# A change to a kernel

A Trainium2 kernel in raw Bass. Each change is traced through the code before it is run; then its result is given, and at the end why.

## The inputs

From the reference program:

~~~python
kernel_name = 'mk_sandwich_d1_jaxref_r4_9a8496'
~~~

The reference program's inputs, by name, type and shape:

~~~text
L0_attn_u: float32 [2, 2048, 256]
L0_attn_in_proj_w: float32 [1024, 256]
L0_attn_out_proj_w: float32 [256, 512]
L0_attn_fwd_conv_w: float32 [512, 1, 4]
L0_attn_fwd_conv_b: float32 [512]
L0_attn_fwd_x_proj_w: float32 [96, 512]
L0_attn_fwd_dt_w: float32 [512, 64]
L0_attn_fwd_dt_b: float32 [512]
L0_attn_fwd_A_log: float32 [512, 16]
L0_attn_fwd_D: float32 [512]
L0_attn_bwd_conv_w: float32 [512, 1, 4]
L0_attn_bwd_conv_b: float32 [512]
L0_attn_bwd_x_proj_w: float32 [96, 512]
L0_attn_bwd_dt_w: float32 [512, 64]
L0_attn_bwd_dt_b: float32 [512]
L0_attn_bwd_A_log: float32 [512, 16]
L0_attn_bwd_D: float32 [512]
L0_ffn_ln1_g: float32 [256]
L0_ffn_ln1_b: float32 [256]
L0_ffn_Wqkv: float32 [256, 768]
L0_ffn_Wproj: float32 [256, 256]
L0_ffn_ln2_g: float32 [256]
L0_ffn_ln2_b: float32 [256]
L0_ffn_Wgate: float32 [256, 8]
L0_ffn_W1: float32 [8, 256, 1024]
L0_ffn_b1: float32 [8, 1024]
L0_ffn_W2: float32 [8, 1024, 256]
L0_ffn_b2: float32 [8, 256]
~~~

## The kernel

This version passes the check below. Parts that the changes do not touch are left out, as marked.

~~~python
from contextlib import ExitStack
import concourse.bass as bass
from concourse import mybir
ACT = mybir.ActivationFunctionType
ALU = mybir.AluOpType
AX_X = mybir.AxisListType.X
F32 = mybir.dt.float32
BF16 = mybir.dt.bfloat16
I32 = mybir.dt.int32
U32 = mybir.dt.uint32
P = 128
B, L, D = 2, 2048, 256
# ... lines 13 to 15 left out
NS = 16
TAPS = 4
HALO = TAPS - 1
RANK = 64
# ... lines 20 to 88 left out
def hold(eng, k):
    eng.sem_inc(k["passed"], 1)
# ... lines 91 to 94 left out
def project_inputs(nc, k, u, in_wT, xin, sz):
    with Stage(nc, "proj") as s:
# ... lines 97 to 147 left out
        def _(dve):
            dve.sem_inc(xn_done, 2)
            dve.sem_inc(x_out, 2 * DT)
            dve.sem_inc(stored_x[0], 16)
            dve.sem_inc(stored_x[1], 16)
# ... lines 153 to 178 left out
        def _(act):
            act.sem_inc(z_out, 2 * DT)
            act.sem_inc(stored_z[0], 16)
            act.sem_inc(stored_z[1], 16)
# ... lines 183 to 197 left out
        def _(pe):
            pe.sem_inc(turned, 2)
# ... lines 200 to 222 left out
def scan_channels(nc, k, xin, y, convw, convb, xpw_dt, xpw_bc, dtw, dtb, alog, dskip):
    with Stage(nc, "scan") as s:
# ... lines 225 to 232 left out
        an = s.sb("an", [P, 2, DT, NS])
# ... lines 234 to 236 left out
        pick = s.sb("pick", [96, 2, NS, P], BF16)
# ... lines 238 to 253 left out
        state = s.sb("state", [P, 2, NS, DT])
# ... lines 255 to 259 left out
        (loaded_w, diags, a_raw, a_ready, conv_mm, conv_out, bc_mm, rk_mm, bc_out, rk_out, bc_h, bc_r1,
         bc_m1, bc_ok, dt_mm, dt_relu, e_ok, u_ok, d_ok, ln_ok, s_ok, dt_ok, front_ok,
         b_mm, c_mm, c_copied, da_ok, dbx_ok, h_ok, hc_ok, acc_ok, y_out, y_stored,
         zeroed, saved, silu_ok, skip_ok, picks) = s.sems(
            "loaded_w", "diags", "a_raw", "a_ready", "conv_mm", "conv_out", "bc_mm", "rk_mm", "bc_out",
            "rk_out", "bc_h", "bc_r1", "bc_m1", "bc_ok", "dt_mm", "dt_relu", "e_ok", "u_ok", "d_ok",
            "ln_ok", "s_ok", "dt_ok", "front_ok", "b_mm", "c_mm", "c_copied", "da_ok", "dbx_ok", "h_ok",
# ... lines 267 to 270 left out
        UNITS = B * NC * 2
# ... lines 272 to 277 left out
        def _(sp):
# ... lines 279 to 288 left out
            for d in range(2):
                sp.wait_ge(conv_out, (UNITS + d) * DT)
                sp.dma_start(xw[d][:, :, :], xinv[0][:, :, 0:C + HALO]).then_inc(loaded_x[d], 16)
        @block.gpsimd
        def _(pool):
            pool.memset(pick[:, :, :, :], 0.0).then_inc(picks, 1)
            for part in range(3):
                pool.wait_ge(picks, part + 1)
                rows = pick[:, :, :, :].rearrange("r w n p -> r (w n) p")
                pool.affine_select(out=rows, in_=rows, compare_op=ALU.not_equal, fill=1.0, base=-32 * part,
                                   pattern=[[-1, 2 * NS], [0, P]], channel_multiplier=1).then_inc(picks, 1)
            pool.sem_inc(hc_ok, 2)
            pool.sem_inc(saved, 2)
            with pool.Fori(0, B) as b:
                pool.wait_ge(saved, b * (2 * NC * NS) + 2)
# ... lines 304 to 307 left out
                with pool.Fori(0, NC) as c:
                    for d in range(2):
                        s0 = ((b * NC + c) * 2 + d) * NS
                        for n in range(NS):
                            pool.wait_ge(h_ok, s0 + n + 3)
                            pool.wait_ge(c_copied, s0 + n + 1)
                            pool.wait_ge(acc_ok, s0 + n + 1)
# ... lines 315 to 321 left out
        def _(act):
# ... lines 323 to 363 left out
            act.sem_inc(conv_out, DT)
# ... lines 365 to 368 left out
            def evacuate(f):
                act.wait_ge(acc_ok, f * NS + 2)
# ... lines 371 to 375 left out
            def decay(d, s0, n):
                act.wait_ge(h_ok, s0 + n + 1)
# ... lines 378 to 380 left out
            def c_rows(s0, n):
                act.wait_ge(c_mm, s0 + n + 1)
                act.wait_ge(hc_ok, s0 + n + 1)
                act.activation(cs[n % 2][:, :], cps[:, :], ACT.Copy).then_inc(c_copied, 1)
            def unit(b, c, d, f):
                s0, o, g = f * NS, 1 - d, f + 1
                for n in range(NS):
                    if n + 1 < NS:
                        decay(d, s0, n + 1)
                    else:
                        act.wait_ge(dt_ok, g + 1)
                        decay(o, s0 + NS, 0)
# ... lines 393 to 396 left out
                    if n + 1 < NS:
                        c_rows(s0, n + 1)
                    else:
                        c_rows(s0 + NS, 0)
# ... lines 401 to 423 left out
            all_units(act, unit)
            evacuate(UNITS)
            store(UNITS)
            act.wait_ge(y_stored, 16 * (UNITS + 2))
        @block.vector
        def _(dve):
            dve.wait_ge(loaded_w, 16 * NW)
            dve.sem_inc(y_stored, 16)
            dve.sem_inc(h_ok, 2)
            dve.tensor_scalar(an[:, :, :, :], an[:, :, :, :], 80.0, None, ALU.min).then_inc(a_raw, 1)
            for d in range(2):
                for m in range(DT):
                    for j in range(TAPS):
                        dve.tensor_scalar(diag[:, d, m, j, :], k["ident"][:, :], cw[:, d, m, j:j + 1], None, ALU.mult)
                    dve.tensor_scalar(ddiag[:, d, m, :], k["ident"][:, :], dk[:, d, m:m + 1], None, ALU.mult)
            dve.memset(acc[:, :, :], 0.0).then_inc(diags, 1)
            dve.wait_ge(a_raw, 2)
            dve.tensor_scalar(an[:, :, :, :], an[:, :, :, :], -1.0, None, ALU.mult).then_inc(a_ready, 1)
            def front_split(d, f):
                dve.wait_ge(bc_out, f + 1)
                sp = split[d]
                dve.tensor_copy(sp[:, :], bc[:, :]).then_inc(bc_h, 1)
                dve.wait_ge(bc_h, f + 1)
                dve.tensor_tensor(bc_r[:, :], bc[:, :], sp[:, :], ALU.subtract).then_inc(bc_r1, 1)
                dve.wait_ge(bc_r1, f + 1)
                dve.tensor_copy(sp[32:64, :], bc_r[32:64, :])
                dve.tensor_copy(bc_m[64:96, :], bc_r[64:96, :]).then_inc(bc_m1, 1)
                dve.wait_ge(bc_m1, f + 1)
                dve.tensor_tensor(sp[64:96, :], bc_r[64:96, :], bc_m[64:96, :], ALU.subtract).then_inc(bc_ok, 1)
            def front_one_plus(f):
                dve.wait_ge(e_ok, f + 1)
                dve.tensor_scalar(uu[:, :, :], ee[:, :, :], 1.0, None, ALU.add).then_inc(u_ok, 1)
                dve.wait_ge(u_ok, f + 1)
                dve.scalar_tensor_tensor(out=ee[:, :, :], in0=uu[:, :, :], scalar=-1.0, in1=ee[:, :, :],
                                         op0=ALU.add, op1=ALU.subtract).then_inc(d_ok, 1)
            def front_softplus(d, f):
                dve.wait_ge(ln_ok, f + 1)
                dve.wait_ge(d_ok, f + 1)
                dve.scalar_tensor_tensor(out=dtx[d][:, :, :], in0=dtx[d][:, :, :], scalar=0.0, in1=ee[:, :, :],
                                         op0=ALU.max, op1=ALU.subtract).then_inc(s_ok, 1)
                dve.wait_ge(s_ok, f + 1)
                dve.tensor_tensor(dt[d][:, :, :], dt[d][:, :, :], dtx[d][:, :, :], ALU.add).then_inc(dt_ok, 1)
                dve.wait_ge(dt_ok, f + 1)
                dve.tensor_tensor(dtx[d][:, :, :], dt[d][:, :, :], xc[d][:, :, :], ALU.mult).then_inc(front_ok, 1)
            def front_all(d, f):
                front_split(d, f)
                front_one_plus(f)
                front_softplus(d, f)
            front_all(0, 0)
            dve.wait_ge(front_ok, 1)
            def inject(d, s0, n):
                dve.wait_ge(h_ok, s0 + n + 1)
                dve.wait_ge(b_mm, s0 + n + 1)
                dve.tensor_tensor(dBx[n % 2][:, :, :], dtx[d][:, :, :],
                                  bps[:, :].unsqueeze(1).broadcast_to([P, DT, C]), ALU.mult).then_inc(dbx_ok, 1)
            def scan(d, s0, n):
                dve.wait_ge(dbx_ok, s0 + n + 1)
                dve.wait_ge(da_ok, s0 + n + 1)
                dve.wait_ge(saved, s0 + n + 1)
                dve.wait_ge(hc_ok, s0 + n + 1)
                r = slice(None) if d == 0 else slice(None, None, -1)
                for m in range(DT):
                    last = dve.tensor_tensor_scan(hh[n % 2][:, m, r], dA[n % 2][:, m, r], dBx[n % 2][:, m, r],
                                                  state[:, d, n, m:m + 1], ALU.mult, ALU.add)
                last.then_inc(h_ok, 1)
            def unit(b, c, d, f):
                s0, o, g = f * NS, 1 - d, f + 1
                dve.wait_ge(zeroed, b + 1)
                for n in range(NS):
                    if n + 1 < NS:
                        inject(d, s0, n + 1)
                    else:
                        dve.wait_ge(front_ok, g + 1)
                        inject(o, s0 + NS, 0)
                    scan(d, s0, n)
                    if n == 8:
                        front_split(o, g)
                    if n == 13:
                        front_one_plus(g)
                    if n == 14:
# ... lines 504 to 509 stand in the diff
            pe.sem_inc(acc_ok, 2)
            pe.wait_ge(diags, 1)
            def front_conv(d, f, nth, taps):
                for m, j in taps:
                    if j == 0:
                        if m == 0:
                            pe.wait_ge(loaded_x[d], nth * 16 + 16)
                        if m >= 2:
                            pe.wait_ge(conv_out, (f + 1) * DT + m - 1)
                        elif not (isinstance(f, int) and f == 0):
                            pe.wait_ge(dt_relu, (f - 1) * DT + m + 3)
                    o = j if d == 0 else HALO - j
                    last = pe.matmul(fr[m % 2][:, :], diag[:, d, m, j, :], xw[d][:, m, o:o + C],
                                     start=j == 0, stop=j == TAPS - 1)
                    if j == TAPS - 1:
                        last.then_inc(conv_mm, 1)
            def front_proj(d, f, steps):
                for which, m in steps:
                    if m == 0 and which == 0:
                        pe.wait_ge(silu_ok, f + 1)
                    rows, w = ((96, wbc), (RANK, wdt))[which]
                    last = pe.matmul(fr[which][0:rows, :], w[:, d, m, :], xc[d][:, m, :], start=m == 0,
                                     stop=m == DT - 1)
                    if m == DT - 1:
                        last.then_inc((bc_mm, rk_mm)[which], 1)
            def front_dt(d, f, m):
                if m == 0:
                    pe.wait_ge(bc_out, f + 1)
                    pe.wait_ge(rk_out, f + 1)
                if m >= 2:
                    pe.wait_ge(dt_relu, f * DT + m - 1)
                pe.matmul(fr[m % 2][:, :], wrk[:, d, m * P:(m + 1) * P], rk[:, :], start=True, stop=True
                          ).then_inc(dt_mm, 1)
            all_taps = [(m, j) for m in range(DT) for j in range(TAPS)]
            all_steps = [(which, m) for which in range(2) for m in range(DT)]
            front_conv(0, 0, 0, all_taps)
            front_proj(0, 0, all_steps)
# ... lines 547 to 555 stand in the diff
                pe.wait_ge(hc_ok, s0 + n + 3)
                for j in range(JT):
                    for m in range(DT):
                        last = pe.matmul(acc[:, j, m * P:(m + 1) * P], hC[n % 2][:, m, j * P:(j + 1) * P],
                                         k["ident"][:, :], start=n == 0 and m == 0, stop=False, is_transpose=True,
                                         skip_group_check=True)
                last.then_inc(acc_ok, 1)
            def skip(d, j):
                for m in range(DT):
                    last = pe.matmul(acc[:, j, m * P:(m + 1) * P], xc[d][:, m, j * P:(j + 1) * P],
                                     ddiag[:, d, m, :], start=False, stop=False, skip_group_check=True)
                if j == JT - 1:
                    last.then_inc(skip_ok, 1)
            late_taps = {1: all_taps[8:11], 2: all_taps[11:14], 3: all_taps[14:16]}
            steps = {5: all_steps[0:3], 6: all_steps[3:6], 7: all_steps[6:8]}
            early_taps = {13: all_taps[0:3], 14: all_taps[3:6], 15: all_taps[6:8]}
            skips = {4: 0, 8: 1, 11: 2, 12: 3}
            def unit(b, c, d, f):
# ... lines 574 to 590 stand in the diff
                    if n in skips:
# ... lines 592 to 599 stand in the diff
    def both(name, lay):
        return np.ascontiguousarray(np.stack([lay(np.asarray(i[f"{d}_{name}"])) for d in ("fwd", "bwd")], 1))
    def vec(a):
        return a.reshape(DT, P).T
    def rows(a):
        return a.T.reshape(DT, P, -1).transpose(1, 0, 2)
    return {
        "convw": both("conv_w", lambda a: rows(a[:, 0, :].T)),
        "convb": both("conv_b", vec),
        "xpw_dt": both("x_proj_w", lambda a: rows(a[:RANK])),
        "xpw_bc": both("x_proj_w", lambda a: rows(np.concatenate([a[RANK:]] * 3))),
        "dtw": both("dt_w", lambda a: a.T),
        "dtb": both("dt_b", vec),
        "alog": both("A_log", lambda a: rows(a.T)),
        "dskip": both("D", vec),
    }
def mix_and_qkv(nc, k, y, sz, u, out_wT, g1, b1, wqkv, rope, x1, xf, qk, va):
    with Stage(nc, "mix") as s:
        yf = [s.sb(f"yf{i}", [P, JT, DI]) for i in range(2)]
        yb = [s.sb(f"yb{i}", [P, JT, DI]) for i in range(2)]
        z = [s.sb(f"z{i}", [P, JT, DI]) for i in range(2)]
        ut = [s.sb(f"ut{i}", [P, JT, D]) for i in range(2)]
        tab = s.sb("tab", [P, 2, NC, JT, 2, HD // 2])
        gated = s.sb("gated", [P, JT, DI])
        gT = s.sb("gT", [P, DT, C])
        wo = s.sb("wo", [P, DT, D])
        wq = s.sb("wq", [P, KD, 3 * D])
        gb = s.sb("gb", [P, 2, D])
        stats = s.sb("stats", [P, 3, JT, 6])
        mv = s.sb("mv", [P, 3, JT, 2])
        rstd = s.sb("rstd", [P, 3, JT])
        x1t = s.sb("x1t", [P, JT, D])
        xft = s.sb("xft", [P, JT, D])
        ht = s.sb("ht", [P, JT, D])
        hT = s.sb("hT", [P, KD, C])
        rc = [s.sb(f"rc{i}", [P, 2, 2, H, HD // 2]) for i in range(2)]
        rs = [s.sb(f"rs{i}", [P, 2, 2, H, HD // 2]) for i in range(2)]
        rot = [s.sb(f"rot{i}", [P, 2, H, HD]) for i in range(2)]
        rest = [s.sb(f"rest{i}", [P, 2, H, HD]) for i in range(2)]
        parts = s.sb("parts", [P, JT, 2, H, 6, HD], BF16)
        vt = [s.sb(f"vt{i}", [P, JT, H, HD + 1]) for i in range(2)]
        heads = [s.sb(f"heads{i}", [STACK, 4, 2, C], BF16) for i in range(2)]
        turn = [s.ps(f"turn{i}", [P, C]) for i in range(2)]
        po = s.ps("po", [P, JT, D])
        pqk = s.ps("pqk", [P, 2, 2, H, HD // 2])
        pv = s.ps("pv", [P, D])
        ph = [s.ps(f"ph{i}", [STACK, 2, C], BF16) for i in range(2)]
        loaded = s.sems("loaded0", "loaded1")
        stored_v = s.pool_dma_sems("stored_v0", "stored_v1")
        stored_h = s.pool_dma_sems("stored_h0", "stored_h1")
        (loaded_w, summed, gated_ok, g_turned, g_out, o_mm, st_ok, mv_ok, log_ok, rstd_ok, n_ok, x1_ok, h_ok,
         h_turned, h_out, qk_mm, v_mm, rc_ok, rot_ok, hi_ok, rest_ok, mid_ok, lo_ok, spread, v_out, hd_turned,
         hd_out_a, hd_out_d, ones_ok, x1_read) = s.sems(
            "loaded_w", "summed", "gated_ok", "g_turned", "g_out", "o_mm", "st_ok", "mv_ok", "log_ok", "rstd_ok",
            "n_ok", "x1_ok", "h_ok", "h_turned", "h_out", "qk_mm", "v_mm", "rc_ok", "rot_ok", "hi_ok", "rest_ok",
            "mid_ok", "lo_ok", "spread", "v_out", "hd_turned", "hd_out_a", "hd_out_d", "ones_ok", "x1_read")
        stored_x1, stored_xf = s.pool_dma_sems("stored_x1", "stored_xf")
        NW = 6
        HB = NC // 2
        szv, uv, x1v, xfv = tok_view(sz), tok_view(u), tok_view(x1), tok_view(xf)
        vav = tok_view(va)
        block = s.block()
        def chunks(eng, body):
            with eng.Fori(0, B) as b:
                for c in range(NC):
                    body(b, c, b * NC + c)
        @block.sync
        def _(sp):
            for dst, src in ((wo[:, :, :], out_wT.rearrange("(k p) m -> p k m", p=P)),
                             (wq[:, :, :], wqkv.rearrange("(k p) m -> p k m", p=P)),
                             (gb[:, 0, :], g1.broadcast_to([P, D])), (gb[:, 1, :], b1.broadcast_to([P, D])),
                             (tab[:, 0, :, :, :, :], rope[0]), (tab[:, 1, :, :, :, :], rope[1])):
                sp.dma_start(dst, src).then_inc(loaded_w, 16)
            def load(b, c, t):
                i = c % 2
                sp.wait_ge(x1_read, t + 1)
                sp.wait_ge(gated_ok, t + 1)
                sp.dma_start(yf[i][:, :, :], y[b * (2 * NC) + (2 * c + 1)]).then_inc(loaded[i], 16)
                sp.dma_start(yb[i][:, :, :], y[b * (2 * NC) + (2 * (NC - 1 - c) + 2)]).then_inc(loaded[i], 16)
                sp.dma_start(z[i][:, :, :], szv[b, c]).then_inc(loaded[i], 16)
# ... lines 680 to 682 left out
        def _(pool):
            for i in range(2):
                pool.memset(vt[i][:, :, :, HD:], 1.0).then_inc(ones_ok, 1)
            pool.sem_inc(gated_ok, 2)
# ... lines 687 to 724 left out
        def _(dve):
            dve.wait_ge(loaded_w, 16 * NW)
            dve.sem_inc(x1_read, 2)
# ... lines 728 to 742 left out
            def chunk(b, c, t):
# ... lines 744 to 751 left out
                dve.sem_inc(x1_read, 1)
# ... lines 753 to 891 left out
def attend(nc, k, qk, va, pick_heads, attnT):
# ... lines 893 to 909 left out
    with Stage(nc, "attend") as s:
# ... lines 911 to 1001 left out
        def _(dve):
            dve.memset(mx[:, :, :], -3.0e38).then_inc(mx_ok, 1)
            dve.sem_inc(s1_read, 2)
# ... lines 1005 to 1053 left out
        def _(act):
            act.sem_inc(s2_read, 2)
# ... lines 1056 to 1094 left out
        def _(pe):
            pe.sem_inc(s2_mm, N2)
# ... lines 1097 to 1186 left out
def route(nc, k, attnT, xf, wproj, g2, b2, wgate, expert_iota, x3, exp_in, slots, gates):
    with Stage(nc, "route") as s:
# ... lines 1189 to 1277 left out
        def _(dve):
            dve.wait_ge(loaded_w, 16 * NW)
            dve.memset(base[:, :], 0.0).then_inc(base_ok, 1)
            dve.sem_inc(x3_ok, 2)
# ... lines 1282 to 1419 left out
def run_experts(nc, k, exp_in, w1, b1, w2, b2, exp_out):
# ... lines 1421 to 1423 left out
    with Stage(nc, "experts") as s:
# ... lines 1425 to 1434 left out
        py = [s.ps(f"py{i}", [P, D]) for i in range(2)]
# ... lines 1436 to 1495 left out
        def _(pe):
            pe.sem_inc(done, 2)
            def body(e, i, nth):
# ... lines 1499 to 1531 left out
                pe.sem_inc(done, 1)
            experts(pe, body)
def combine(nc, k, exp_out, slots, gates, x3, x1, out):
    with Stage(nc, "combine") as s:
        idx = k["offsets"]
        gt = [s.sb(f"gt{i}", [P, JT, 2]) for i in range(2)]
        rows = [s.sb(f"rows{i}", [P, JT, 2, D]) for i in range(2)]
# ... lines 1539 to 1564 left out
        def _(pool):
            def fetch(b, c, t, i, nth):
# ... lines 1567 to 1572 left out
                for j in range(JT):
                    for w in range(2):
                        pool.indirect_dma_start(
                            out=rows[i][:, j, w, :], out_offset=None, in_=exp_out,
# ... lines 1577 to 1580 left out
        def _(dve):
            dve.sem_inc(out_ok, 2)
            dve.sem_inc(two_ok, 2)
            def chunk(b, c, t, i, nth):
# ... lines 1585 to 1587 left out
                for j in range(JT):
                    last = dve.scalar_tensor_tensor(out=x3t[i][:, j, :], in0=rows[i][:, j, 0, :],
# ... lines 1590 to 1593 left out
                for j in range(JT):
                    last = dve.scalar_tensor_tensor(out=ot[i][:, j, :], in0=rows[i][:, j, 1, :],
# ... lines 1596 to 1701 left out
~~~

## The check

Each version is built for the chip and then run in the instruction-level simulator with its race detector on. The run must end, and the outputs must be finite and agree with the reference within bounds. A version can fail by a data race, a semaphore race, a deadlock, NaN or inf, wrong values, a read of memory that it has not written, or a refusal by the build. The simulator fills memory that was never written with NaN and refuses most reads of bytes that still belong to an earlier tile.

## Change 1, to the kernel above

~~~diff
--- before.py
+++ after.py
@@ -504,6 +504,8 @@
                         front_softplus(o, g)
             inject(0, 0, 0)
             all_units(dve, unit)
+            dve.wait_ge(dbx_ok, UNITS * NS + 1)
+            dve.sem_inc(dbx_ok, 1)
         @block.tensor
         def _(pe):
             pe.wait_ge(loaded_w, 16 * NW)
@@ -547,9 +549,10 @@
             for m in range(DT):
                 front_dt(0, 0, m)
             front_conv(1, 1, 0, all_taps[0:8])
-            def rows(d, s0, n):
+            def b_row(d, s0, n):
                 pe.wait_ge(dbx_ok, s0 + n)
                 pe.matmul(bps[:, :], pick[:, 0, n, :], split[d][:, :], start=True, stop=True).then_inc(b_mm, 1)
+            def c_row(d, s0, n):
                 pe.wait_ge(c_copied, s0 + n)
                 pe.matmul(cps[:, :], pick[:, 1, n, :], split[d][:, :], start=True, stop=True).then_inc(c_mm, 1)
             def add(s0, n):
@@ -574,17 +577,21 @@
                 s0, o, g = f * NS, 1 - d, f + 1
                 for n in range(NS):
                     if n + 2 < NS:
-                        rows(d, s0, n + 2)
+                        c_row(d, s0, n + 2)
                     else:
-                        if n + 2 == NS:
-                            pe.wait_ge(bc_ok, f + 2)
-                        rows(o, s0 + NS, n + 2 - NS)
+                        c_row(o, s0 + NS, n + 2 - NS)
                     front_conv(o, g, 0, late_taps.get(n, []))
                     front_proj(o, g, steps.get(n, []))
                     if n in (9, 10):
                         for m in range(2 * n - 18, 2 * n - 16):
                             front_dt(o, g, m)
                     front_conv(d, f + 2, b * NC + c + 1, early_taps.get(n, []))
+                    if n + 3 < NS:
+                        b_row(d, s0, n + 3)
+                    else:
+                        if n + 3 == NS:
+                            pe.wait_ge(bc_ok, f + 2)
+                        b_row(o, s0 + NS, n + 3 - NS)
                     if n == 0:
                         pe.wait_ge(y_out, f + 1)
                     add(s0, n)
@@ -592,8 +599,10 @@
                         skip(d, skips[n])
             pe.wait_ge(bc_ok, 1)
             pe.wait_ge(picks, 4)
-            rows(0, 0, 0)
-            rows(0, 0, 1)
+            for n in range(2):
+                b_row(0, 0, n)
+                c_row(0, 0, n)
+            b_row(0, 0, 2)
             all_units(pe, unit)
 def scan_layouts(i):
     import numpy as np
~~~

### Trace

**Step 1. The hunks.**
- Vector tail: after `all_units(dve, unit)`, a wait `dbx_ok >= UNITS*NS + 1` and `dve.sem_inc(dbx_ok, 1)`.
- `rows` is split into `b_row` (waits `dbx_ok`, writes `bps`, increments `b_mm`) and `c_row` (waits `c_copied`, writes `cps`, increments `c_mm`).
- `unit` on PE: `c_row` stays at the top with distance 2. `b_row` moves behind the front work, ahead of the `y_out` wait and `add`, with distance 3. The `bc_ok` wait moves from n=14 to n=13.
- Prologue: b0, c0, b1, c1, b2.

**Step 2. Sizes.** `B, L, D = 2, 2048, 256`, TAPS=4, NS=16. `all_taps[14:16]` and `all_steps[6:8]` give DT=4. PE indexes `acc[:, j, m*P]`. The line defining NC is left out; with C=512, NC=4 and UNITS=16. No buffer, shape or operand is new, so there is no space sum to form.

**Step 3. Is `bps` overwritten while Vector reads it?** Let k be a global index. `b_row` waits `dbx_ok >= k`. Only inject increments that semaphore inside the loop, so injects 0..k-1 have finished. Inject k waits `b_mm >= k+1`.
- In the prologue, b0 waits 0, b1 waits 1 and b2 waits 2.
- In unit 0, n=0, b3 waits `s0+3 = 3`. At n=7, b10 waits 10. At n=15, `b_row(o, s0+16, 2)` is index s0+18 and waits `s0+16+2`.

The indices run without gap or repeat over unit borders: n=13, 14, 15 give next-unit rows 0, 1, 2, and n=0 then gives row 3. The single buffer therefore keeps a strict handshake. `wait_ge(dbx_ok, s0 + n)` closes it.

**Step 4. `cps`.** `c_row` keeps its place and its wait `c_copied >= k`. Prologue c0 and c1, then n=0 gives c2; n=14 and n=15 give next-unit 0 and 1. The sequence is unchanged.

**Step 5. Does any row read `split[o]` before it is ready?** The first read of `split[o]` is now `b_row(o, .., 0)` at n=13, right behind `pe.wait_ge(bc_ok, f + 2)`. The first `c_row(o, ..)` comes at n=14, later on the same in-order PE stream. `front_split(o, g)` raises `bc_ok` to g+1 = f+2 in Vector trip 8. In the last unit, f=15 needs 17, and `front_all(0,0)` plus 16 units give 17.

**Step 6. Is `split[o]` overwritten while old rows still read it?** Its last reads in the previous unit are b15 at n=12 and c15 at n=13. Vector rewrites it after scan 8 of this unit. That scan waited on `hc_ok`, Pool had waited on `c_copied`, and ACT had waited on `c_mm`, all past c15. The b rows are covered by `b_mm`.

**Step 7. Start-up deadlock?** b2 waits `dbx_ok >= 2`, which is inject 1. That sits in Vector unit 0, n=0, before scan 0. It needs `zeroed >= 1`, `h_ok >= 2` (preset by 2) and `b_mm >= 2`, which b1 gives. c1, in front of b2, waits `c_copied >= 1`, which ACT reaches from c0 with `hc_ok` preset to 2; the ACT prologue call is left out, but this wait is not new. Nothing there needs PE to enter the loop.

**Step 8. Steady-state cycle?** At trip n, `b_row(n+3)` needs inject n+2. This inject waits `h_ok >= s0+n+3`, so scans through n are done. PE has not yet issued add n. Does scan n, or anything before it, need add n?
- Scan n needs `hc_ok >= s0+n+1`, which is Pool's item n-2. Pool's item n needs `acc_ok >= s0+n+1`, which with the preset of 2 means adds through n-2.
- ACT `decay(n)` needs scan n-2.
- Inject n+2 needs `b_mm >= s0+n+3`, from the row issued one trip before.

None needs add n. Add n itself already required scan n through Pool. The extra demands are therefore only Vector's trip-n tails and the new-unit wait.

**Step 9. The tails.**
- n=8: b11 waits behind `front_split`, which needs `bc_out`. The last bc matmul is in PE trip 6. ACT may advance through `c_rows`, whose hc items need no add later than 7.
- n=13: b16 waits behind `front_one_plus`. The dt matmuls are issued at n=9 and 10.
- n=14: b17 needs inject 16, behind `front_ok`. ACT's ln is in left-out lines. Formerly the same row index 17 was waited for at the top of trip 15, ahead of trip 15's front work. Only add 14 now sits behind it. ACT waits on PE's accumulator only through evacuate, for whole units, and `skip_ok` is raised at n=12.
- At the front work of trip n, PE has seen inject n+1 both before and after the change. The order of front matmuls against Vector is therefore unchanged.

**Step 10. The batch border, n=15.** `b_row(.., 2)` needs inject 17, behind `zeroed >= b+1` of the next batch. Pool must finish item 15 of the old batch, which needs `acc_ok >= s0+16`, adds through 13. PE has issued add 14. The saved states need scan 15, not add 15; the line that increments `saved` is left out. `evacuate(f)` needs `f*NS+2`, so it needs add 15 of unit f-1, and the tail call `evacuate(UNITS)` places the evacuation of a unit in the following unit. No cycle shows.

**Step 11. n=0 and `y_out`.** b3 is ahead of the `y_out` wait and needs scan 0 of the unit. Its decay was issued in the old unit's trip 15. All previous adds are issued, so ACT can evacuate. `acc` is still written only after the `y_out` wait.

**Step 12. The end.** The last `b_row` is index 258 and waits `dbx_ok >= 258`. Injects number 1 + 256 = 257. Would PE hang one short? The added increment raises it to 258. Is it a semaphore race, since a sequencer increment does not wait for engine work? `dve.wait_ge(dbx_ok, UNITS * NS + 1)` holds it until inject 256 has completed, so PE's wait for 257 cannot be met by it. Row 258 overwrites unread `bps` on the same engine, from valid `split[0]` and `pick`.

**Step 13. Did another engine use `b_mm` as proof of an add?** Formerly `b_mm` for k implied add k-3. Vector writes no `acc` or `hC` in the loop. Its `hh` reuse is guarded by `hc_ok`, and Pool's `hC` reuse by `acc_ok`. Nothing printed leans on the lost order.

**Step 14. Weighing.** The riskiest access is the earlier overwrite of `bps`, closed by `pe.wait_ge(dbx_ok, s0 + n)`. The riskiest count is 258 at the end, closed by the added wait and increment. The left-out ACT lines keep a small doubt about a cycle. The forecast is a pass.

Verdict before the run: it passes the check (chance of passing: 91 in 100).

### Result

The version passed the check.

## Why change 1 passed

A near version deadlocked:

~~~text
DeadlockException: Deadlock detected!
simulate(): machine quiescent with 39 timeline(s) still parked — deadlock:
  core 0 I-1802: parked on SemWait { wait: SyncWait { sync_type: semaphore, id: 158, ant_name: Some("scan_acc_ok"), wait_mode: sem_ge_imm, wait_value: Some(258), wait_reg: None }, receive_overhead_ns: 4 }
  core 0 I-3332: parked on SemWait { wait: SyncWait { sync_type: semaphore, id: 155, ant_name: Some("scan_dbx_ok"), wait_mode: sem_ge_reg, wait_value: None, wait_reg: Some("PE_tmp_3329") }, receive_overhead_ns: 29 }
~~~

From that version to this one:

~~~diff
--- before.py
+++ after.py
@@ -505,4 +505,6 @@
             inject(0, 0, 0)
             all_units(dve, unit)
+            dve.wait_ge(dbx_ok, UNITS * NS + 1)
+            dve.sem_inc(dbx_ok, 1)
         @block.tensor
         def _(pe):
~~~

The weakest place is the end of the scan, because the row for `bps` now runs three items ahead while Vector injects only one item ahead.

In PE's last trip (f=15, n=15), `b_row(o, s0 + NS, n + 3 - NS)` waits for `dbx_ok` at 240+16+2 = 258. Vector's injects number one before the loop plus 16·16 in it, 257 in all. The old `rows`, at distance 2, asked for at most 257.

The added `dve.sem_inc(dbx_ok, 1)` supplies the missing count. `dve.wait_ge(dbx_ok, UNITS * NS + 1)` holds it back until inject 256 has finished, so it cannot stand in for an unfinished inject.

The near version lacks just these two lines. Its message parks one wait on `scan_dbx_ok` with a register value, likely PE's 258. The other, on `scan_acc_ok` at 258, fits ACT's `evacuate(UNITS)`: the last `add` stands behind the parked `b_row`, leaving `acc_ok` at 257.

Elsewhere `pe.wait_ge(dbx_ok, s0 + n)` lets row k into `bps` only after injects through k-1. The deciding rule, that a wait must not exceed the increments that can reach it, comes from the code's counts and the message.

The trace in hindsight. The forecast was right. Step 12 decided it: final wait 258, 257 injects, and one held increment closing the gap; the near version's deadlock bears this out. Step 2 assumed C=512 for UNITS=16; the message's `scan_acc_ok` value 258 = 16·16+2 confirms the 16. Steps 7, 9 and 10 leaned on left-out ACT lines and on the unseen increment of `saved`. The pass settles for the simulator that no cycle arises at start-up, at the tails or at the batch border; a run on a chip is not run.

To carry over. When a producer's lookahead over one shared buffer is lengthened, recount its last wait against every increment its consumer makes. If an increment is added to make up the total, check that it is ordered after the consumer's last real one.
